# A change to a kernel

A Trainium2 kernel in Tile for eight cores. Each change is traced through the code before it is run; then its result is given, and at the end why.

## The inputs

From the reference program:

~~~python
kernel_name = 'mk_adj_ffn_d1_adj_r2_994187'
~~~

The reference program's inputs, by name, type and shape, before any split over the cores:

~~~text
x: bfloat16 [8192, 128]
adj: bfloat16 [8192, 8192]
L0_gnn_W: bfloat16 [128, 128]
L0_ffn_ln1_w: bfloat16 [128]
L0_ffn_ln2_w: bfloat16 [128]
L0_ffn_wq: bfloat16 [128, 128]
L0_ffn_wk: bfloat16 [64, 128]
L0_ffn_wv: bfloat16 [64, 128]
L0_ffn_wo: bfloat16 [128, 128]
L0_ffn_router_w: bfloat16 [8, 128]
L0_ffn_w1: bfloat16 [8, 341, 128]
L0_ffn_w2: bfloat16 [8, 128, 341]
L0_ffn_w3: bfloat16 [8, 341, 128]
~~~

## The kernel

This version passes the check below.

~~~python
from contextlib import ExitStack
import ml_dtypes
import numpy as np
import concourse.bass as bass
from concourse import mybir
F32 = mybir.dt.float32
F16 = mybir.dt.float16
BF16 = mybir.dt.bfloat16
F8 = mybir.dt.float8e4
ACTF = mybir.ActivationFunctionType
ALU = mybir.AluOpType
AXX = mybir.AxisListType.X
NT, NC, NB = 8192, 8, 8
HID, NE = 341, 8
HF = HID * NE
NK = 22
PAIRS = [(t, e) for e in range(NE) for t in range(NK) if max(128 * t, HID * e) < min(128 * t + 128, HID * e + HID)]
NP = len(PAIRS)
N_AT = 16
def input_shard_spec():
    return {}
def _tables():
    inv = 1.0 / 10000.0 ** (np.arange(0, 32, 2, dtype=np.float32) / 32)
    fr = np.outer(np.arange(NT, dtype=np.float32), inv)
    emb = np.concatenate([fr, fr], axis=-1).astype(np.float32)
    rope = np.zeros((NC, 128, NB, 2, 128), np.float32)
    for c in range(NC):
        for j, f in enumerate((np.cos, np.sin)):
            rope[c, :, :, j] = np.tile(f(emb[c::8]).T, (4, 1)).reshape(128, NB, 128)
    mask = np.zeros((NC, 128, 2, 2, 2, 32), np.float32)
    k = np.arange(128)
    key = 8 * (k % 16) + k // 16
    for c in range(NC):
        m = (key[:, None] <= 8 * np.arange(16)[None] + c).astype(np.float32)
        mask[c, :, :, 0, :, :16] = m[:, None, None]
        mask[c, :, :, 0, :, 16:] = 1.0
        mask[c, :, :, 1, :, 16:] = m[:, None, None]
    cst = np.zeros((128, NP + 2), np.float32)
    for n, (t, e) in enumerate(PAIRS):
        h = 128 * t + np.arange(128)
        cst[:, n] = 0.5 * ((h >= HID * e) & (h < HID * e + HID))
    dup = (np.arange(128) // 32) % 2
    cst[:, NP] = dup
    cst[:, NP + 1] = 1.0 - 2.0 * dup
    return rope.reshape(NC, 128, NB * 256), mask.reshape(NC, 128, 256).astype(ml_dtypes.bfloat16), cst
def _gnn_order():
    t_in = [4.3 + 1.59 * (n + 1) for n in range(4 * NB)]
    s_ok = [1e9] * NB
    free, slot, ready, left = list(range(N_AT)), {}, {}, {}
    todo = [(i, b) for i in range(NB) for b in range(NB)]
    order, t, n = [], 4.3, 0
    while n < 4 * NB or todo:
        if n < 4 * NB and t_in[n] <= t and free:
            i, q = divmod(n, 4)
            slot[i, q] = free.pop(0)
            t += 1.1
            ready[i, q] = t + 1.4
            left[i, q] = 2
            if q == 3:
                s_ok[i] = t + (7.0 if i < NB - 1 else 4.0)
            order.append(("T", i, q))
            n += 1
            continue
        for i, b in todo:
            if ready.get((i, b // 2), 1e9) <= t and s_ok[b] <= t:
                todo.remove((i, b))
                t += 0.55
                order.append(("P", i, b))
                left[i, b // 2] -= 1
                if not left[i, b // 2]:
                    free.append(slot[i, b // 2])
                break
        else:
            t += 0.05
    return order, slot
def kernel(tc, ins, outs):
    nc = tc.nc
    out = outs[0]
    rope_np, mask_np, cst_np = _tables()
    rope_d = nc.inline_tensor(rope_np, name="rope_tab")
    mask_d = nc.inline_tensor(mask_np, name="mask_tab")
    cst_d = nc.inline_tensor(cst_np, name="cst_tab")
    id_d = nc.inline_tensor(np.eye(128, dtype=np.float32), name="eye_tab")
    pid = nc.sync.partition_id()
    x_src = ins["x"][:, :].rearrange("(a p c) d -> c p a d", c=NC, p=128)[bass.ds(pid, 1)].rearrange("o p a d -> (o p) a d")
    a_src = ins["adj"][:, :].rearrange("(a p c) j -> c a p j", c=NC, p=128)[bass.ds(pid, 1)]
    rope_src = rope_d[:, :, :][bass.ds(pid, 1)].rearrange("o p (a f) -> (o p) a f", a=NB)
    out_v = out[:, :].rearrange("(a p c) d -> a p c d", p=128, c=NC)
    es = ExitStack()
    with es:
        sb = es.enter_context(tc.sbuf_pool(name="sb", bufs=1))
        wk = es.enter_context(tc.sbuf_pool(name="wk", bufs=2))
        ps = es.enter_context(tc.psum_pool(name="ps", bufs=1))
        def ps_s(shape, dt=F32, name="s"):
            return ps.tile(shape, dt, name=name, tag="s", bufs=2)
        def ps_m(shape, dt=F32, name="m"):
            return ps.tile(shape, dt, name=name, tag="m", bufs=1)
        x_bf = sb.tile([128, NB, 128], BF16, name="x_bf")
        nc.sync.dma_start(out=x_bf[:], in_=x_src)
        idf = sb.tile([128, 128], F32, name="idf")
        nc.scalar.dma_start(out=idf[:], in_=id_d[:, :])
        wg_n = sb.tile([128, 128], BF16, name="wg_n")
        nc.scalar.dma_start(out=wg_n[:], in_=ins["L0_gnn_W"][:, :])
        cst = sb.tile([128, NP + 2], F32, name="cst")
        nc.scalar.dma_start(out=cst[:], in_=cst_d[:, :])
        wq_n = sb.tile([128, 128], BF16, name="wq_n")
        nc.scalar.dma_start(out=wq_n[:], in_=ins["L0_ffn_wq"][:, :])
        wkv_n = sb.tile([128, 128], BF16, name="wkv_n")
        nc.scalar.dma_start(out=wkv_n[0:64, :], in_=ins["L0_ffn_wk"][:, :])
        nc.scalar.dma_start(out=wkv_n[64:128, :], in_=ins["L0_ffn_wv"][:, :])
        wo_n = sb.tile([128, 128], BF16, name="wo_n")
        nc.scalar.dma_start(out=wo_n[:], in_=ins["L0_ffn_wo"][:, :])
        rw_n = sb.tile([8, 128], BF16, name="rw_n")
        nc.scalar.dma_start(out=rw_n[:], in_=ins["L0_ffn_router_w"][:, :])
        ln_n = sb.tile([128, 2], BF16, name="ln_n")
        nc.scalar.dma_start(out=ln_n[:, 0:1], in_=ins["L0_ffn_ln1_w"].rearrange("(c o) -> c o", o=1))
        nc.scalar.dma_start(out=ln_n[:, 1:2], in_=ins["L0_ffn_ln2_w"].rearrange("(c o) -> c o", o=1))
        mask = sb.tile([128, 8, 32], BF16, name="mask")
        idb = sb.tile([128, 128], BF16, name="idb")
        nc.vector.tensor_copy(idb[:], idf[:])
        idh = sb.tile([128, 128], F16, name="idh")
        nc.vector.tensor_copy(idh[:], idf[:])
        mhalf = sb.tile([128, 8], F32, name="mhalf")
        nc.gpsimd.memset(mhalf[:], -0.5)
        def powm(o, i, n):
            nc.gpsimd.tensor_tensor(o, i, mhalf[:, :n], ALU.pow)
        S_all = [sb.tile([128, NC, 128], F16, name=f"S{a}") for a in range(NB)]
        S_own = [sb.tile([128, 128], F16, name=f"So{a}") for a in range(NB)]
        KV = [sb.tile([128, NC, 192], F16, name=f"KV{a}") for a in range(NB)]
        KV_own = [sb.tile([128, 192], F16, name=f"KVo{a}") for a in range(NB)]
        Kp = [sb.tile([128, 8, 128], F16, name=f"Kp{a}") for a in range(NB)]
        QT = sb.tile([128, NB, 2, 128], F16, name="QT")
        V = [sb.tile([128, 8, 2, 33], F16, name=f"V{a}") for a in range(NB)]
        for a in range(NB):
            nc.gpsimd.memset(V[a][:, :, :, 32:33], 1.0)
        dinv = sb.tile([128, NB], F32, name="dinv")
        x1 = [sb.tile([128, 128], F32, name=f"x1_{a}") for a in range(NB)]
        mvx = sb.tile([128, NB, 2], F32, name="mvx")
        rrx = sb.tile([128, NB, 2], F32, name="rrx")
        R_all = [t[:].bitcast(BF16) for t in S_all]
        lsave = sb.tile([128, NB, 4], F32, name="lsave")
        diagP = []
        for t in range(4):
            P = sb.tile([128, 2, 2, 2, 128], BF16, name=f"dP{t}")
            if t:
                nc.gpsimd.memset(P[:].rearrange("p g s h q -> p (g s h) q")[:, :, 0 : 32 * t], 0.0)
            diagP.append(P)
        shared = [t[:] for t in S_all + KV]
        cc = es.enter_context(tc.collective(replica_groups=[list(range(NC))], shared_outs=shared, sems=3 * NB))
        def allgather(dst, src, slot):
            inc = cc.remote_dma_broadcast_einops(dst, src, remote_sem=cc.sems[slot], repeat="R p f -> S p R f")
            cc.wait_inc(cc.sems[slot], inc, acquire=[dst])
        acc = [ps.tile([128, 4, 128], F32, name=f"acc{i}", tag=f"acc{i}", bufs=1) for i in range(2)]
        acc_started = [False, False]
        def acc_mm(i, lhsT, rhs):
            t = acc[i % 2]
            nc.tensor.matmul(t[:, i // 2, :], lhsT, rhs, start=not acc_started[i % 2], stop=True, skip_group_check=True)
            acc_started[i % 2] = True
        gnn = ExitStack()
        atp = gnn.enter_context(tc.sbuf_pool(name="atp", bufs=1))
        anp = gnn.enter_context(tc.sbuf_pool(name="anp", bufs=4))
        AT_slots = [atp.tile([128, 2, NC, 128], BF16, name=f"at{i}") for i in range(N_AT)]
        s32 = atp.tile([128, NB, 128], F32, name="s32")
        order, slot = _gnn_order()
        WgT = sb.tile([128, 128], BF16, name="WgT")
        pw = ps_m([128, 128], BF16)
        nc.tensor.transpose(pw[:], wg_n[:], idb[:])
        nc.vector.tensor_copy(WgT[:], pw[:])
        mv0 = sb.tile([128, NB, 2], F32, name="mv0")
        for a in range(NB):
            st = wk.tile([128, 6], F32, name="st")
            nc.vector.bn_stats(st[:], x_bf[:, a, :])
            nc.vector.bn_aggr(mv0[:, a, :], st[:])
        ve0 = sb.tile([128, NB], F32, name="ve0")
        nc.vector.tensor_scalar(ve0[:], mv0[:, :, 1], 1e-5, None, ALU.add)
        r0 = sb.tile([128, NB], F32, name="r0")
        powm(r0[:], ve0[:], NB)
        def support(a):
            ln = wk.tile([128, 128], F16, name="ln")
            nc.vector.tensor_scalar(ln[:], x_bf[:, a, :], mv0[:, a, 0:1], r0[:, a : a + 1], ALU.subtract, ALU.mult)
            pt = ps_m([128, 128], F16)
            nc.tensor.transpose(pt[:], ln[:], idh[:])
            lnT = wk.tile([128, 128], F16, name="lnT")
            nc.vector.tensor_copy(lnT[:], pt[:])
            pp = ps_m([128, 128])
            nc.tensor.matmul(pp[:], lnT[:], WgT[:], start=True, stop=True)
            nc.vector.tensor_copy(s32[:, a, :], pp[:])
        rs = {}
        def transposes(a, q):
            if q == 0:
                rs[a] = wk.tile([128, 4], F32, name="rs")
            An = anp.tile([128, 2048], BF16, name="An")
            nc.sync.dma_start(out=An[:], in_=a_src[:, a].rearrange("o p j -> (o p) j")[:, q * 2048 : q * 2048 + 2048])
            if q < 3:
                junk = wk.tile([128, 2048], BF16, name="junk", bufs=1)
                nc.scalar.activation(junk[:], An[:], ACTF.Copy, accum_out=rs[a][:, q : q + 1])
            else:
                junk = wk.tile([128, 1024], BF16, name="junk8", bufs=1)
                nc.vector.scalar_tensor_tensor(junk[:], An[:, 0:1024], 1.0, An[:, 1024:2048], ALU.mult, ALU.add, accum_out=rs[a][:, q : q + 1])
            pt = ps_s([128, 2, NC, 128], BF16)
            Av = An[:].rearrange("p (b l c) -> p b c l", b=2, c=NC)
            for b2 in range(2):
                for c in range(NC):
                    nc.tensor.transpose(pt[:, b2, c, :], Av[:, b2, c, :], idb[:])
            at = AT_slots[slot[a, q]]
            nc.vector.tensor_copy(at[:].rearrange("p b c i -> p (b c i)"), pt[:].rearrange("p b c i -> p (b c i)"))
            if q == 3:
                r3 = wk.tile([128, 1], F32, name="r3")
                nc.vector.tensor_reduce(r3[:], rs[a][:], AXX, ALU.add)
                deg = wk.tile([128, 1], F32, name="deg")
                nc.vector.tensor_scalar(deg[:], r3[:], 1.0, None, ALU.add)
                powm(dinv[:, a : a + 1], deg[:], 1)
                nc.vector.tensor_scalar(S_own[a][:], s32[:, a, :], dinv[:, a : a + 1], None, ALU.mult)
                allgather(S_all[a][:], S_own[a][:], a)
                acc_mm(a, idh[:], S_own[a][:])
        def product(i, b):
            at = AT_slots[slot[i, b // 2]]
            for c in range(NC):
                acc_mm(i, at[:, b % 2, c, :], S_all[b][:, c, :])
        lnw = sb.tile([128, 2], F32, name="lnw")
        Wn = sb.tile([128, 3, 128], BF16, name="Wn")
        Wr = sb.tile([128, 3, 128], BF16, name="Wr")
        WvT = sb.tile([128, 64], BF16, name="WvT")
        WoT = sb.tile([128, 128], BF16, name="WoT")
        RwT = sb.tile([128, 8], F32, name="RwT")
        def att_weights():
            nc.sync.dma_start(out=mask[:], in_=mask_d[:, :, :][bass.ds(pid, 1)].rearrange("o p l -> (o p) l"))
            nc.vector.tensor_copy(lnw[:], ln_n[:])
            def rot_weights(m, src):
                for u in range(2):
                    wn = Wn[:, m, :].rearrange("c (g u f d) -> c g u f d", g=2, u=2, f=2)[:, :, u]
                    wr = Wr[:, m, :].rearrange("c (g u f d) -> c g u f d", g=2, u=2, f=2)[:, :, u]
                    nc.vector.tensor_copy(wn, src)
                    nc.vector.tensor_scalar(wr[:, :, 0, :], src[:, :, 1, :], -1.0, None, ALU.mult)
                    nc.vector.tensor_copy(wr[:, :, 1, :], src[:, :, 0, :])
            pt = ps_m([128, 128], BF16)
            nc.tensor.transpose(pt[:], wq_n[:], idb[:])
            qv = pt[:].rearrange("c (g h f d) -> c h g f d", g=2, h=2, f=2)
            for h2 in range(2):
                rot_weights(h2, qv[:, h2])
            pt = ps_m([128, 128], BF16)
            nc.tensor.transpose(pt[:], wkv_n[:], idb[:])
            rot_weights(2, pt[:, 0:64].rearrange("c (g f d) -> c g f d", g=2, f=2))
            nc.vector.tensor_copy(WvT[:], pt[:, 64:128])
            pt = ps_m([128, 128], BF16)
            nc.tensor.transpose(pt[:], wo_n[:], idb[:])
            nc.vector.tensor_copy(WoT[:], pt[:])
            pt = ps_m([128, 8], BF16)
            nc.tensor.transpose(pt[:], rw_n[:], idb[0:8, 0:8])
            nc.vector.tensor_copy(RwT[:], pt[:])
        def tail(a):
            rp = wk.tile([128, 2, 128], F32, name="rp", bufs=3)
            nc.sync.dma_start(out=rp[:].rearrange("p t l -> p (t l)"), in_=rope_src[:, a])
            t1 = wk.tile([128, 128], F32, name="t1")
            nc.vector.tensor_scalar(t1[:], acc[a % 2][:, a // 2, :], dinv[:, a : a + 1], 0.0, ALU.mult, ALU.max)
            nc.vector.tensor_tensor(x1[a][:], t1[:], x_bf[:, a, :], ALU.add)
            st = wk.tile([128, 6], F32, name="st")
            nc.vector.bn_stats(st[:], x1[a][:])
            nc.vector.bn_aggr(mvx[:, a, :], st[:])
            v2 = wk.tile([128, 2], F32, name="v2")
            nc.vector.tensor_scalar(v2[:, 0:1], mvx[:, a, 1:2], 1.0 + 1e-6, 1e-11, ALU.mult, ALU.add)
            nc.vector.tensor_scalar(v2[:, 1:2], mvx[:, a, 1:2], 1e-5, None, ALU.add)
            powm(rrx[:, a, :], v2[:], 2)
            hn = wk.tile([128, 128], F32, name="hn")
            nc.vector.tensor_scalar(hn[:], x1[a][:], mvx[:, a, 0:1], rrx[:, a, 0:1], ALU.subtract, ALU.mult)
            yield
            pt = ps_m([128, 128])
            nc.tensor.transpose(pt[:], hn[:], idf[:])
            hT = wk.tile([128, 2, 128], BF16, name="hT")
            nc.vector.tensor_scalar(hT[:, 0, :], pt[:], lnw[:, 0:1], None, ALU.mult)
            nc.vector.scalar_tensor_tensor(hT[:, 1, :], pt[:], lnw[:, 0:1], hT[:, 0, :], ALU.mult, ALU.subtract)
            yield
            pn = ps_m([128, 3, 128])
            for m in range(3):
                for u in range(2):
                    nc.tensor.matmul(pn[:, m, :], Wn[:, m, :], hT[:, u, :], start=(u == 0), stop=(u == 1))
            ta = wk.tile([128, 3, 128], F32, name="ta")
            nc.vector.tensor_tensor(ta[:], pn[:], rp[:, 0:1, :].to_broadcast([128, 3, 128]), ALU.mult)
            yield
            pr = ps_m([128, 512])
            prv = pr[:, 0:384].rearrange("p (m l) -> p m l", m=3)
            for m in range(3):
                for u in range(2):
                    nc.tensor.matmul(prv[:, m, :], Wr[:, m, :], hT[:, u, :], start=(u == 0), stop=(u == 1))
            for hf in range(2):
                for u in range(2):
                    nc.tensor.matmul(pr[64 * hf : 64 * hf + 64, 384:448], WvT[:], hT[:, u, 64 * hf : 64 * hf + 64], start=(u == 0), stop=(u == 1))
            tb = wk.tile([128, 3, 128], F32, name="tb")
            nc.vector.tensor_tensor(tb[:], prv, rp[:, 1:2, :].to_broadcast([128, 3, 128]), ALU.mult)
            nc.vector.tensor_copy(KV_own[a][:, 128:192], pr[:, 384:448])
            ks = wk.tile([128, 128], F32, name="ks")
            nc.vector.tensor_tensor(ks[:], ta[:, 2, :], tb[:, 2, :], ALU.add)
            k16 = wk.tile([128, 128], F16, name="k16")
            nc.vector.tensor_scalar(k16[:], ks[:], cst[:, NP + 1 : NP + 2], None, ALU.mult)
            nc.vector.scalar_tensor_tensor(KV_own[a][:, 0:128], ks[:], cst[:, NP : NP + 1], k16[:], ALU.mult, ALU.add)
            allgather(KV[a][:], KV_own[a][:], NB + a)
            nc.vector.tensor_tensor(QT[:, a], ta[:, 0:2, :], tb[:, 0:2, :], ALU.add)
            yield
            yield
            yield
            nc.vector.tensor_copy(Kp[a][:].rearrange("p s (c r) -> p s c r", c=NC), KV[a][:, :, 0:128].rearrange("p c (s r) -> p s c r", r=16))
            vt = wk.tile([128, 4, 128], F16, name="vt")
            nc.vector.tensor_copy(vt[:].rearrange("p s (c r) -> p s c r", c=NC), KV[a][:, :, 128:192].rearrange("p c (s r) -> p s c r", r=16))
            yield
            pv = ps_m([128, 4, 128], F16)
            for t in range(4):
                nc.tensor.transpose(pv[:, t, :], vt[:, t, :], idh[:])
            for h in range(2):
                nc.vector.tensor_copy(V[a][:, 4 * h : 4 * h + 4, :, 0:32], pv[:, :, 64 * h : 64 * h + 64].rearrange("p t (g d) -> p t g d", g=2))
            yield
        late = {}
        def moe_weights():
            moe = es.enter_context(tc.sbuf_pool(name="moe", bufs=1, reuse_waits="tile"))
            mwk = es.enter_context(tc.sbuf_pool(name="mwk", bufs=2, reuse_waits="tile"))
            late["mwk"] = mwk
            late["W1T"] = W1T = moe.tile([128, NK, 128], BF16, name="W1T")
            late["W3T"] = W3T = moe.tile([128, NK, 128], BF16, name="W3T")
            late["W2T"] = W2T = moe.tile([128, NP, 128], BF16, name="W2T")
            late["R_own"] = [moe.tile([128, 128], BF16, name=f"Ro{a}") for a in range(NB)]
            wn = []
            for n in ("L0_ffn_w1", "L0_ffn_w3"):
                w = mwk.tile([128, NK, 128], BF16, name="wn", bufs=2)
                nc.gpsimd.memset(w[32:64, NK - 1, :], 0.0)
                nc.gpsimd.memset(w[64:128, NK - 1, :], 0.0)
                src = ins[n][:, :, :].rearrange("e h c -> (e h) c")
                nc.sync.dma_start(out=w[:, 0 : NK - 1, :], in_=src[0 : 128 * (NK - 1)].rearrange("(t p) c -> p t c", p=128))
                nc.sync.dma_start(out=w[0 : HF - 128 * (NK - 1), NK - 1, :], in_=src[128 * (NK - 1) :])
                wn.append(w)
            w2n = mwk.tile([128, NK * 128], BF16, name="w2n", bufs=1)
            nc.gpsimd.memset(w2n[:, HF:], 0.0)
            nc.sync.dma_start(out=w2n[:, 0:HF].rearrange("c (e h) -> c e h", e=NE), in_=ins["L0_ffn_w2"][:, :, :].rearrange("e c h -> c e h"))
            yield
            yield
            for w, WT in zip(wn, (W1T, W3T)):
                for t0 in range(0, NK, 4):
                    n = min(4, NK - t0)
                    pt = ps_m([128, 4, 128], BF16)
                    for t in range(n):
                        nc.tensor.transpose(pt[:, t, :], w[:, t0 + t, :], idb[:])
                    nc.vector.tensor_copy(WT[:, t0 : t0 + n, :], pt[:, 0:n, :])
                    yield
            for p0 in range(0, NP, 4):
                n = min(4, NP - p0)
                pt = ps_m([128, 4, 128], BF16)
                for j in range(n):
                    t = PAIRS[p0 + j][0]
                    nc.tensor.transpose(pt[:, j, :], w2n[:, 128 * t : 128 * t + 128], idb[:])
                for j in range(n):
                    nc.vector.tensor_scalar(W2T[:, p0 + j, :], pt[:, j, :], cst[:, p0 + j : p0 + j + 1], None, ALU.mult)
                yield
        fronts = {}
        def front(a):
            mwk, yb = late["mwk"], ybs[a]
            pt = ps_m([128, 128], F16)
            nc.tensor.transpose(pt[:], yb[:].rearrange("p h d -> p (h d)"), idh[:])
            yT = mwk.tile([128, 128], F16, name="yT")
            nc.vector.tensor_copy(yT[:], pt[:])
            yr = mwk.tile([128, 128], F32, name="yr")
            nc.vector.tensor_scalar(yr[:], x1[a][:], mvx[:, a, 0:1], rrx[:, a, 1:2], ALU.subtract, ALU.mult)
            yield
            po = ps_m([128, 128])
            nc.tensor.matmul(po[:], yT[:], WoT[:], start=True, stop=True)
            xa = mwk.tile([128, 128], F32, name="xa")
            nc.vector.tensor_tensor(xa[:], po[:], yr[:], ALU.add)
            sq = mwk.tile([128, 128], F32, name="sq")
            ss = mwk.tile([128, 1], F32, name="ss")
            nc.vector.scalar_tensor_tensor(sq[:], xa[:], 1.0, xa[:], ALU.mult, ALU.mult, accum_out=ss[:])
            ms = mwk.tile([128, 1], F32, name="ms")
            nc.vector.tensor_scalar(ms[:], ss[:], 1.0 / 128, 1e-6, ALU.mult, ALU.add)
            rf = mwk.tile([128, 1], F32, name="rf")
            powm(rf[:], ms[:], 1)
            base = mwk.tile([128, 128], F32, name="base")
            nc.gpsimd.tensor_tensor(base[:], xa[:], x1[a][:], ALU.add)
            fl = mwk.tile([128, 128], F32, name="fl")
            nc.vector.tensor_scalar(fl[:], xa[:], rf[:], None, ALU.mult)
            yield
            pf = ps_m([128, 128])
            nc.tensor.transpose(pf[:], fl[:], idf[:])
            fTb = mwk.tile([128, 128], F16, name="fTb")
            nc.vector.tensor_scalar(fTb[:], pf[:], lnw[:, 1:2], None, ALU.mult)
            fT = mwk.tile([128, 128], F32, name="fT")
            nc.vector.tensor_scalar(fT[:], pf[:], lnw[:, 1:2], None, ALU.mult)
            yield
            pr = ps_m([128, 8])
            nc.tensor.matmul(pr[:], fT[:], RwT[:], start=True, stop=True)
            lg = mwk.tile([128, 8], F32, name="lg")
            nc.vector.tensor_copy(lg[:], pr[:])
            m8 = mwk.tile([128, 8], F32, name="m8")
            nc.vector.max(m8[:], lg[:])
            nm = mwk.tile([128, 1], F32, name="nm")
            nc.vector.tensor_scalar(nm[:], m8[:, 0:1], -1.0, None, ALU.mult)
            yield
            ex = mwk.tile([128, 8], F32, name="ex")
            Z = mwk.tile([128, 1], F32, name="Z")
            nc.scalar.activation(ex[:], lg[:], ACTF.Exp, bias=nm[:], accum_out=Z[:])
            em = mwk.tile([128, 8], F32, name="em")
            s2_ = mwk.tile([128, 1], F32, name="s2_")
            nc.vector.scalar_tensor_tensor(em[:], lg[:], m8[:, 1:2], ex[:], ALU.is_ge, ALU.mult, accum_out=s2_[:])
            den = mwk.tile([128, 1], F32, name="den")
            nc.vector.scalar_tensor_tensor(den[:], Z[:], 1e-9, s2_[:], ALU.mult, ALU.add)
            rd = mwk.tile([128, 1], F32, name="rd")
            nc.vector.reciprocal(rd[:], den[:])
            gt = mwk.tile([128, 8], F32, name="gt")
            nc.vector.tensor_scalar(gt[:], em[:], rd[:], None, ALU.mult)
            fronts[a] = fTb, gt, base
            yield
        def experts(a):
            mwk, W1T, W3T, W2T, R_own = (late[n] for n in ("mwk", "W1T", "W3T", "W2T", "R_own"))
            fTb, gt, base = fronts[a]
            hh = [mwk.tile([128, 2, 128], BF16, name="hh", bufs=NK) for _ in range(NK // 2)]
            def act_part(n, h):
                th = mwk.tile([128, 2, 128], F32, name="th")
                nc.scalar.activation(th[:], h[:, 0:2], ACTF.Tanh, scale=0.5)
                qq = mwk.tile([128, 2, 128], F32, name="qq")
                nc.vector.scalar_tensor_tensor(qq[:], th[:], 1.0, h[:, 0:2], ALU.add, ALU.mult)
                nc.vector.tensor_tensor(hh[n][:], qq[:], h[:, 2:4], ALU.mult)
            pend = None
            for n in range(NK // 2):
                h = ps.tile([128, 4, 128], F32, name="h13", tag=f"acc{n % 2}", bufs=1)
                for j in range(2):
                    nc.tensor.matmul(h[:, j, :], W1T[:, 2 * n + j, :], fTb[:], start=True, stop=True)
                for j in range(2):
                    nc.tensor.matmul(h[:, 2 + j, :], W3T[:, 2 * n + j, :], fTb[:], start=True, stop=True)
                if pend:
                    act_part(*pend)
                pend = (n, h)
                yield
            act_part(*pend)
            yield
            prev = base
            for half in range(2):
                pm = ps_m([128, 4, 128])
                for e4 in range(4):
                    mine = [k for k in range(NP) if PAIRS[k][1] == 4 * half + e4]
                    for k in mine:
                        t = PAIRS[k][0]
                        nc.tensor.matmul(pm[:, e4, :], hh[t // 2][:, t % 2, :], W2T[:, k, :], start=(k == mine[0]), stop=(k == mine[-1]))
                for e4 in range(4):
                    e = half * 4 + e4
                    nxt = R_own[a] if e == NE - 1 else mwk.tile([128, 128], F32, name="mo")
                    nc.vector.scalar_tensor_tensor(nxt[:], pm[:, e4, :], gt[:, e : e + 1], prev[:], ALU.mult, ALU.add)
                    prev = nxt
                yield
            allgather(R_all[a], R_own[a][:], 2 * NB + a)
            nc.sync.dma_start(out=out_v[a], in_=R_all[a])
        SC = float(32.0**-0.5)
        def scores(a, s0):
            diag = s0 >= 8 * a
            q0 = 16 * (s0 - 8 * a) if diag else 0
            sc = ps_s([128, 2, 2, 2, 128])
            for s2 in range(2):
                s = s0 + s2
                for g in range(2):
                    gs = slice(64 * g, 64 * g + 64)
                    nc.tensor.matmul(sc[:, g, s2, :, q0:], Kp[s // 8][gs, s % 8, :], QT[gs, a, :, q0:], start=True, stop=True)
            P = diagP[q0 // 32] if diag else wk.tile([128, 2, 2, 2, 128], BF16, name="P", bufs=3)
            Pf = P[:].rearrange("p g s h q -> p (g s h) q")
            nc.scalar.activation(Pf[:, :, q0:], sc[:].rearrange("p g s h q -> p (g s h) q")[:, :, q0:], ACTF.Exp, scale=SC)
            if diag:
                nc.vector.tensor_tensor(Pf[:, :, q0 : q0 + 32], Pf[:, :, q0 : q0 + 32], mask[:], ALU.mult)
            return P
        ybs = {}
        cur = {}
        def values(a, s0, P):
            if s0 == 0:
                cur["O"] = ps.tile([128, 4, 33], F32, name="O", tag="o", bufs=1)
            O = cur["O"]
            for s2 in range(2):
                s = s0 + s2
                for g in range(2):
                    for h2 in range(2):
                        nc.tensor.matmul(
                            O[:, 2 * g + h2, :], P[:, g, s2, h2, :], V[s // 8][:, s % 8, g, :],
                            start=(s == 0 and g == 0 and h2 == 0), stop=True, skip_group_check=True,
                        )
            if s0 == 8 * a + 6:
                nc.vector.tensor_copy(lsave[:, a, :], O[:, :, 32])
                rl = wk.tile([128, 4], F32, name="rl")
                nc.vector.reciprocal(rl[:], lsave[:, a, :])
                yb = wk.tile([128, 4, 32], F16, name="yb", bufs=NB)
                nc.vector.tensor_tensor(yb[:], O[:, :, 0:32], rl[:].rearrange("p (h o) -> p h o", o=1).to_broadcast([128, 4, 32]), ALU.mult)
                ybs[a] = yb
        pos = 0
        emitted_tails = set()
        gens = []
        left = {i: NB for i in range(NB)}
        def gnn_step():
            nonlocal pos
            k, i, j = order[pos]
            if k == "T":
                transposes(i, j)
            else:
                product(i, j)
                left[i] -= 1
                if not left[i]:
                    gens.append(("tail", i, tail(i)))
            if pos in (3, 7, 11, 15, 19, 23, 27):
                support(1 + pos // 4)
            if pos == 30:
                att_weights()
            pos += 1
        def advance(kind):
            done = False
            for item in [it for it in gens if it[0] == kind]:
                done = True
                try:
                    next(item[2])
                except StopIteration:
                    gens.remove(item)
                    if kind == "tail":
                        emitted_tails.add(item[1])
                    else:
                        ended.add((kind, item[1]))
            return done
        ended = set()
        started = set()
        def start(kind, i, make):
            if (kind, i) not in started:
                started.add((kind, i))
                gens.append((kind, i, make()))
        def backlog():
            if pos < len(order):
                gnn_step()
            advance("tail")
        def post_step():
            if len(emitted_tails) < NB:
                return
            if ("w", 0) not in started:
                gnn.close()
                start("w", 0, moe_weights)
            advance("w")
            if ("w", 0) not in ended:
                return
            for a in range(NB):
                if a in ybs and (a == 0 or ("front", a - 1) in ended) and (a < 2 or ("experts", a - 2) in ended):
                    start("front", a, lambda: front(a))
                if ("front", a) in ended and (a == 0 or ("experts", a - 1) in ended):
                    start("experts", a, lambda: experts(a))
            advance("front")
            advance("experts")
        support(0)
        while 0 not in emitted_tails:
            backlog()
        quanta = [(a, s0) for a in range(NB) for s0 in range(0, 8 * a + 8, 2)]
        pend = []
        for a, s0 in quanta:
            while a not in emitted_tails:
                backlog()
            P = scores(a, s0)
            if len(pend) == 2:
                values(*pend.pop(0))
            pend.append((a, s0, P))
            for _ in range(2):
                backlog()
                post_step()
        for p in pend:
            values(*p)
        while ("experts", NB - 1) not in ended:
            post_step()
~~~

## The check

Each version is built for the chip and then run in the instruction-level simulator with its race detector on. The run must end, and the outputs must be finite and agree with the reference within bounds. A version can fail by a data race, a semaphore race, a deadlock, NaN or inf, wrong values, a read of memory that it has not written, or a refusal by the build. The simulator fills memory that was never written with NaN and refuses most reads of bytes that still belong to an earlier tile. Tile gives a tile its slot at its first write; tiles of one tag take their slots in the order in which the code first writes them, while other ready work may be reordered; a deadlock over slots is found when the kernel is built.

## Change 1, to the kernel above

~~~diff
--- before.py
+++ after.py
@@ -178,10 +178,12 @@
         def support(a):
             ln = wk.tile([128, 128], F16, name="ln")
             nc.vector.tensor_scalar(ln[:], x_bf[:, a, :], mv0[:, a, 0:1], r0[:, a : a + 1], ALU.subtract, ALU.mult)
+            yield "m"
             pt = ps_m([128, 128], F16)
             nc.tensor.transpose(pt[:], ln[:], idh[:])
             lnT = wk.tile([128, 128], F16, name="lnT")
             nc.vector.tensor_copy(lnT[:], pt[:])
+            yield "m"
             pp = ps_m([128, 128])
             nc.tensor.matmul(pp[:], lnT[:], WgT[:], start=True, stop=True)
             nc.vector.tensor_copy(s32[:, a, :], pp[:])
@@ -204,16 +206,18 @@
                     nc.tensor.transpose(pt[:, b2, c, :], Av[:, b2, c, :], idb[:])
             at = AT_slots[slot[a, q]]
             nc.vector.tensor_copy(at[:].rearrange("p b c i -> p (b c i)"), pt[:].rearrange("p b c i -> p (b c i)"))
-            if q == 3:
-                r3 = wk.tile([128, 1], F32, name="r3")
-                nc.vector.tensor_reduce(r3[:], rs[a][:], AXX, ALU.add)
-                deg = wk.tile([128, 1], F32, name="deg")
-                nc.vector.tensor_scalar(deg[:], r3[:], 1.0, None, ALU.add)
-                powm(dinv[:, a : a + 1], deg[:], 1)
-                nc.vector.tensor_scalar(S_own[a][:], s32[:, a, :], dinv[:, a : a + 1], None, ALU.mult)
-                allgather(S_all[a][:], S_own[a][:], a)
-                acc_mm(a, idh[:], S_own[a][:])
+        def degrees(a):
+            r3 = wk.tile([128, 1], F32, name="r3")
+            nc.vector.tensor_reduce(r3[:], rs[a][:], AXX, ALU.add)
+            deg = wk.tile([128, 1], F32, name="deg")
+            nc.vector.tensor_scalar(deg[:], r3[:], 1.0, None, ALU.add)
+            powm(dinv[:, a : a + 1], deg[:], 1)
+        def send_support(a):
+            nc.vector.tensor_scalar(S_own[a][:], s32[:, a, :], dinv[:, a : a + 1], None, ALU.mult)
+            allgather(S_all[a][:], S_own[a][:], a)
         def product(i, b):
+            if b == i:
+                acc_mm(i, idh[:], S_own[i][:])
             at = AT_slots[slot[i, b // 2]]
             for c in range(NC):
                 acc_mm(i, at[:, b % 2, c, :], S_all[b][:, c, :])
@@ -233,25 +237,36 @@
                     nc.vector.tensor_copy(wn, src)
                     nc.vector.tensor_scalar(wr[:, :, 0, :], src[:, :, 1, :], -1.0, None, ALU.mult)
                     nc.vector.tensor_copy(wr[:, :, 1, :], src[:, :, 0, :])
+            yield "m"
             pt = ps_m([128, 128], BF16)
             nc.tensor.transpose(pt[:], wq_n[:], idb[:])
-            qv = pt[:].rearrange("c (g h f d) -> c h g f d", g=2, h=2, f=2)
+            qn = wk.tile([128, 128], BF16, name="qn", bufs=1)
+            nc.vector.tensor_copy(qn[:], pt[:])
+            yield "x"
+            qv = qn[:].rearrange("c (g h f d) -> c h g f d", g=2, h=2, f=2)
             for h2 in range(2):
                 rot_weights(h2, qv[:, h2])
+                yield "m"
             pt = ps_m([128, 128], BF16)
             nc.tensor.transpose(pt[:], wkv_n[:], idb[:])
-            rot_weights(2, pt[:, 0:64].rearrange("c (g f d) -> c g f d", g=2, f=2))
-            nc.vector.tensor_copy(WvT[:], pt[:, 64:128])
+            qn = wk.tile([128, 128], BF16, name="qn", bufs=1)
+            nc.vector.tensor_copy(qn[:], pt[:])
+            yield "x"
+            rot_weights(2, qn[:, 0:64].rearrange("c (g f d) -> c g f d", g=2, f=2))
+            nc.vector.tensor_copy(WvT[:], qn[:, 64:128])
+            yield "m"
             pt = ps_m([128, 128], BF16)
             nc.tensor.transpose(pt[:], wo_n[:], idb[:])
             nc.vector.tensor_copy(WoT[:], pt[:])
+            yield "m"
             pt = ps_m([128, 8], BF16)
             nc.tensor.transpose(pt[:], rw_n[:], idb[0:8, 0:8])
             nc.vector.tensor_copy(RwT[:], pt[:])
         def tail(a):
             rp = wk.tile([128, 2, 128], F32, name="rp", bufs=3)
             nc.sync.dma_start(out=rp[:].rearrange("p t l -> p (t l)"), in_=rope_src[:, a])
-            t1 = wk.tile([128, 128], F32, name="t1")
+            yield "x"
+            t1 = wk.tile([128, 128], F32, name="t1", bufs=1)
             nc.vector.tensor_scalar(t1[:], acc[a % 2][:, a // 2, :], dinv[:, a : a + 1], 0.0, ALU.mult, ALU.max)
             nc.vector.tensor_tensor(x1[a][:], t1[:], x_bf[:, a, :], ALU.add)
             st = wk.tile([128, 6], F32, name="st")
@@ -261,22 +276,23 @@
             nc.vector.tensor_scalar(v2[:, 0:1], mvx[:, a, 1:2], 1.0 + 1e-6, 1e-11, ALU.mult, ALU.add)
             nc.vector.tensor_scalar(v2[:, 1:2], mvx[:, a, 1:2], 1e-5, None, ALU.add)
             powm(rrx[:, a, :], v2[:], 2)
+            yield "x"
             hn = wk.tile([128, 128], F32, name="hn")
             nc.vector.tensor_scalar(hn[:], x1[a][:], mvx[:, a, 0:1], rrx[:, a, 0:1], ALU.subtract, ALU.mult)
-            yield
+            yield "m"
             pt = ps_m([128, 128])
             nc.tensor.transpose(pt[:], hn[:], idf[:])
             hT = wk.tile([128, 2, 128], BF16, name="hT")
             nc.vector.tensor_scalar(hT[:, 0, :], pt[:], lnw[:, 0:1], None, ALU.mult)
             nc.vector.scalar_tensor_tensor(hT[:, 1, :], pt[:], lnw[:, 0:1], hT[:, 0, :], ALU.mult, ALU.subtract)
-            yield
+            yield "m"
             pn = ps_m([128, 3, 128])
             for m in range(3):
                 for u in range(2):
                     nc.tensor.matmul(pn[:, m, :], Wn[:, m, :], hT[:, u, :], start=(u == 0), stop=(u == 1))
             ta = wk.tile([128, 3, 128], F32, name="ta")
             nc.vector.tensor_tensor(ta[:], pn[:], rp[:, 0:1, :].to_broadcast([128, 3, 128]), ALU.mult)
-            yield
+            yield "m"
             pr = ps_m([128, 512])
             prv = pr[:, 0:384].rearrange("p (m l) -> p m l", m=3)
             for m in range(3):
@@ -295,19 +311,18 @@
             nc.vector.scalar_tensor_tensor(KV_own[a][:, 0:128], ks[:], cst[:, NP : NP + 1], k16[:], ALU.mult, ALU.add)
             allgather(KV[a][:], KV_own[a][:], NB + a)
             nc.vector.tensor_tensor(QT[:, a], ta[:, 0:2, :], tb[:, 0:2, :], ALU.add)
-            yield
-            yield
-            yield
+            yield "w"
+            yield "w"
+            yield "x"
             nc.vector.tensor_copy(Kp[a][:].rearrange("p s (c r) -> p s c r", c=NC), KV[a][:, :, 0:128].rearrange("p c (s r) -> p s c r", r=16))
             vt = wk.tile([128, 4, 128], F16, name="vt")
             nc.vector.tensor_copy(vt[:].rearrange("p s (c r) -> p s c r", c=NC), KV[a][:, :, 128:192].rearrange("p c (s r) -> p s c r", r=16))
-            yield
+            yield "m"
             pv = ps_m([128, 4, 128], F16)
             for t in range(4):
                 nc.tensor.transpose(pv[:, t, :], vt[:, t, :], idh[:])
             for h in range(2):
                 nc.vector.tensor_copy(V[a][:, 4 * h : 4 * h + 4, :, 0:32], pv[:, :, 64 * h : 64 * h + 64].rearrange("p t (g d) -> p t g d", g=2))
-            yield
         late = {}
         def moe_weights():
             moe = es.enter_context(tc.sbuf_pool(name="moe", bufs=1, reuse_waits="tile"))
@@ -329,8 +344,8 @@
             w2n = mwk.tile([128, NK * 128], BF16, name="w2n", bufs=1)
             nc.gpsimd.memset(w2n[:, HF:], 0.0)
             nc.sync.dma_start(out=w2n[:, 0:HF].rearrange("c (e h) -> c e h", e=NE), in_=ins["L0_ffn_w2"][:, :, :].rearrange("e c h -> c e h"))
-            yield
-            yield
+            yield "w"
+            yield "m"
             for w, WT in zip(wn, (W1T, W3T)):
                 for t0 in range(0, NK, 4):
                     n = min(4, NK - t0)
@@ -338,7 +353,7 @@
                     for t in range(n):
                         nc.tensor.transpose(pt[:, t, :], w[:, t0 + t, :], idb[:])
                     nc.vector.tensor_copy(WT[:, t0 : t0 + n, :], pt[:, 0:n, :])
-                    yield
+                    yield "m"
             for p0 in range(0, NP, 4):
                 n = min(4, NP - p0)
                 pt = ps_m([128, 4, 128], BF16)
@@ -347,7 +362,7 @@
                     nc.tensor.transpose(pt[:, j, :], w2n[:, 128 * t : 128 * t + 128], idb[:])
                 for j in range(n):
                     nc.vector.tensor_scalar(W2T[:, p0 + j, :], pt[:, j, :], cst[:, p0 + j : p0 + j + 1], None, ALU.mult)
-                yield
+                yield "m"
         fronts = {}
         def front(a):
             mwk, yb = late["mwk"], ybs[a]
@@ -357,7 +372,7 @@
             nc.vector.tensor_copy(yT[:], pt[:])
             yr = mwk.tile([128, 128], F32, name="yr")
             nc.vector.tensor_scalar(yr[:], x1[a][:], mvx[:, a, 0:1], rrx[:, a, 1:2], ALU.subtract, ALU.mult)
-            yield
+            yield "m"
             po = ps_m([128, 128])
             nc.tensor.matmul(po[:], yT[:], WoT[:], start=True, stop=True)
             xa = mwk.tile([128, 128], F32, name="xa")
@@ -369,18 +384,19 @@
             nc.vector.tensor_scalar(ms[:], ss[:], 1.0 / 128, 1e-6, ALU.mult, ALU.add)
             rf = mwk.tile([128, 1], F32, name="rf")
             powm(rf[:], ms[:], 1)
+            yield "x"
             base = mwk.tile([128, 128], F32, name="base")
             nc.gpsimd.tensor_tensor(base[:], xa[:], x1[a][:], ALU.add)
             fl = mwk.tile([128, 128], F32, name="fl")
             nc.vector.tensor_scalar(fl[:], xa[:], rf[:], None, ALU.mult)
-            yield
+            yield "m"
             pf = ps_m([128, 128])
             nc.tensor.transpose(pf[:], fl[:], idf[:])
             fTb = mwk.tile([128, 128], F16, name="fTb")
             nc.vector.tensor_scalar(fTb[:], pf[:], lnw[:, 1:2], None, ALU.mult)
             fT = mwk.tile([128, 128], F32, name="fT")
             nc.vector.tensor_scalar(fT[:], pf[:], lnw[:, 1:2], None, ALU.mult)
-            yield
+            yield "m"
             pr = ps_m([128, 8])
             nc.tensor.matmul(pr[:], fT[:], RwT[:], start=True, stop=True)
             lg = mwk.tile([128, 8], F32, name="lg")
@@ -389,7 +405,7 @@
             nc.vector.max(m8[:], lg[:])
             nm = mwk.tile([128, 1], F32, name="nm")
             nc.vector.tensor_scalar(nm[:], m8[:, 0:1], -1.0, None, ALU.mult)
-            yield
+            yield "x"
             ex = mwk.tile([128, 8], F32, name="ex")
             Z = mwk.tile([128, 1], F32, name="Z")
             nc.scalar.activation(ex[:], lg[:], ACTF.Exp, bias=nm[:], accum_out=Z[:])
@@ -403,7 +419,6 @@
             gt = mwk.tile([128, 8], F32, name="gt")
             nc.vector.tensor_scalar(gt[:], em[:], rd[:], None, ALU.mult)
             fronts[a] = fTb, gt, base
-            yield
         def experts(a):
             mwk, W1T, W3T, W2T, R_own = (late[n] for n in ("mwk", "W1T", "W3T", "W2T", "R_own"))
             fTb, gt, base = fronts[a]
@@ -429,12 +444,13 @@
             yield
             prev = base
             for half in range(2):
-                pm = ps_m([128, 4, 128])
+                pm = ps.tile([128, 4, 128], F32, name="pm", tag=f"acc{(half + 1) % 2}", bufs=1)
                 for e4 in range(4):
                     mine = [k for k in range(NP) if PAIRS[k][1] == 4 * half + e4]
                     for k in mine:
                         t = PAIRS[k][0]
                         nc.tensor.matmul(pm[:, e4, :], hh[t // 2][:, t % 2, :], W2T[:, k, :], start=(k == mine[0]), stop=(k == mine[-1]))
+                yield
                 for e4 in range(4):
                     e = half * 4 + e4
                     nxt = R_own[a] if e == NE - 1 else mwk.tile([128, 128], F32, name="mo")
@@ -456,9 +472,12 @@
             P = diagP[q0 // 32] if diag else wk.tile([128, 2, 2, 2, 128], BF16, name="P", bufs=3)
             Pf = P[:].rearrange("p g s h q -> p (g s h) q")
             nc.scalar.activation(Pf[:, :, q0:], sc[:].rearrange("p g s h q -> p (g s h) q")[:, :, q0:], ACTF.Exp, scale=SC)
-            if diag:
+            return P
+        def causal(s0, a, P):
+            if s0 >= 8 * a:
+                q0 = 16 * (s0 - 8 * a)
+                Pf = P[:].rearrange("p g s h q -> p (g s h) q")
                 nc.vector.tensor_tensor(Pf[:, :, q0 : q0 + 32], Pf[:, :, q0 : q0 + 32], mask[:], ALU.mult)
-            return P
         ybs = {}
         cur = {}
         def values(a, s0, P):
@@ -474,61 +493,74 @@
                             start=(s == 0 and g == 0 and h2 == 0), stop=True, skip_group_check=True,
                         )
             if s0 == 8 * a + 6:
+                finish.append((a, O))
+        finish = []
+        def normalise():
+            while finish:
+                a, O = finish.pop()
                 nc.vector.tensor_copy(lsave[:, a, :], O[:, :, 32])
                 rl = wk.tile([128, 4], F32, name="rl")
                 nc.vector.reciprocal(rl[:], lsave[:, a, :])
                 yb = wk.tile([128, 4, 32], F16, name="yb", bufs=NB)
                 nc.vector.tensor_tensor(yb[:], O[:, :, 0:32], rl[:].rearrange("p (h o) -> p h o", o=1).to_broadcast([128, 4, 32]), ALU.mult)
                 ybs[a] = yb
+        ended, started, gens = set(), set(), []
         pos = 0
-        emitted_tails = set()
-        gens = []
         left = {i: NB for i in range(NB)}
+        def start(kind, i, make):
+            if (kind, i) not in started:
+                started.add((kind, i))
+                gens.append([kind, i, make(), "x"])
+        def run(kinds, m=1):
+            for it in [it for it in gens if it[0] in kinds]:
+                if it[3] == "m":
+                    if not m:
+                        continue
+                    m -= 1
+                try:
+                    it[3] = next(it[2])
+                except StopIteration:
+                    gens.remove(it)
+                    ended.add((it[0], it[1]))
+            return m
+        late_steps = []
         def gnn_step():
             nonlocal pos
+            if pos == len(order):
+                return False
             k, i, j = order[pos]
-            if k == "T":
-                transposes(i, j)
-            else:
+            pos += 1
+            if k == "P":
                 product(i, j)
                 left[i] -= 1
                 if not left[i]:
-                    gens.append(("tail", i, tail(i)))
-            if pos in (3, 7, 11, 15, 19, 23, 27):
-                support(1 + pos // 4)
-            if pos == 30:
-                att_weights()
-            pos += 1
-        def advance(kind):
-            done = False
-            for item in [it for it in gens if it[0] == kind]:
-                done = True
-                try:
-                    next(item[2])
-                except StopIteration:
-                    gens.remove(item)
-                    if kind == "tail":
-                        emitted_tails.add(item[1])
-                    else:
-                        ended.add((kind, item[1]))
-            return done
-        ended = set()
-        started = set()
-        def start(kind, i, make):
-            if (kind, i) not in started:
-                started.add((kind, i))
-                gens.append((kind, i, make()))
-        def backlog():
-            if pos < len(order):
-                gnn_step()
-            advance("tail")
-        def post_step():
-            if len(emitted_tails) < NB:
+                    start("tail", i, lambda: tail(i))
+                return True
+            transposes(i, j)
+            for a in range(NB):
+                if a < 2 or ("sup", a - 2) in ended:
+                    start("sup", a, lambda: support(a))
+            if ("sup", NB - 1) in ended:
+                start("attw", 0, att_weights)
+            run(("sup", "attw"))
+            todo, late_steps[:] = list(late_steps), []
+            for f in todo:
+                f()
+            if j == 3:
+                degrees(i)
+                if i == NB - 1:
+                    send_support(i)
+                else:
+                    late_steps.append(lambda: send_support(i))
+            return True
+        def tails():
+            return all(("tail", i) in ended for i in range(NB))
+        def posts():
+            if not tails():
                 return
             if ("w", 0) not in started:
                 gnn.close()
                 start("w", 0, moe_weights)
-            advance("w")
             if ("w", 0) not in ended:
                 return
             for a in range(NB):
@@ -536,24 +568,33 @@
                     start("front", a, lambda: front(a))
                 if ("front", a) in ended and (a == 0 or ("experts", a - 1) in ended):
                     start("experts", a, lambda: experts(a))
-            advance("front")
-            advance("experts")
-        support(0)
-        while 0 not in emitted_tails:
-            backlog()
+        es.enter_context(tc.manual_schedule(engines={mybir.EngineType.PE, mybir.EngineType.Activation, mybir.EngineType.DVE, mybir.EngineType.Pool, mybir.EngineType.SP}))
+        while ("tail", 0) not in ended:
+            gnn_step()
+            run(("tail",))
         quanta = [(a, s0) for a in range(NB) for s0 in range(0, 8 * a + 8, 2)]
         pend = []
         for a, s0 in quanta:
-            while a not in emitted_tails:
-                backlog()
+            while ("tail", a) not in ended:
+                gnn_step()
+                run(("tail",))
             P = scores(a, s0)
+            posts()
+            run(("tail", "w", "front"))
+            normalise()
+            gnn_step()
+            run(("experts",))
+            if pend:
+                causal(*pend[-1])
             if len(pend) == 2:
-                values(*pend.pop(0))
-            pend.append((a, s0, P))
-            for _ in range(2):
-                backlog()
-                post_step()
-        for p in pend:
-            values(*p)
+                s_, a_, P_ = pend.pop(0)
+                values(a_, s_, P_)
+            pend.append((s0, a, P))
+        causal(*pend[-1])
+        for s_, a_, P_ in pend:
+            values(a_, s_, P_)
+        normalise()
         while ("experts", NB - 1) not in ended:
-            post_step()
+            posts()
+            run(("w", "front"))
+            run(("experts",))
~~~

### Trace

1. Hunks in order.
- `support` becomes a generator with two `yield "m"`; it touches wk tags ln and lnT, PSUM tag m and s32.
- The `q == 3` block is split into `degrees` and `send_support`; the S_own matmul moves into `product` at `b == i`.
- `att_weights` becomes a generator. The q and kv transposes pass through a new wk tile `qn` (bufs=1).
- `tail` gets labelled yields, two new ones, and t1 with bufs=1; its last yield goes. moe_weights and front get labels, and front gets a new yield.
- `pm` moves from tag m to tags acc1 and acc0.
- The mask multiply moves to `causal`; the O evacuation moves to `normalise`.
- `run(kinds, m=1)` replaces `advance`: one item in state "m" per call.
- `tc.manual_schedule(engines={PE, Activation, DVE, Pool, SP})` is entered before the loops.

2. Are supports written before they are sent? Each T step calls `run(("sup", "attw"))` with one "m". T1 runs the first part of sup0 and sup1. T2 and T3 finish sup0, T4 and T5 sup1, so sup k ends at T step 2k+3 and sup7 at T17. `send_support(a)` runs in T step 4a+5 (a=7: in T32). For a=0 that is T5 against T3; for a=7, T32 against T17. Closed by these counts; `if a < 2 or ("sup", a - 2) in ended` keeps ln and lnT within two live tiles.

3. Does att_weights finish in time? It starts at T18 and has eight parts, one per T step, so it ends at T25. No tail starts before T32, since P(i,7) needs `s_ok[7]`. Wn, Wr, WvT and lnw are therefore written before any tail reads them. In `qn`, both halves are read by rot_weights before the second tile's first write. No fault.

4. Can a product read S_all[b] before the deferred send? The send comes at the next T after T(b,3), while P(.,b) waits about 7 µs. Running `_gnn_order` by hand with n counted from 0: n=3 ends near 11.8, P(0,0) comes after n=8. Slots run out first at n=19: n=19 ends near 38.2, n=20 near 39.85, s_ok[4] is 45.2. n=23 ends near 45.35, s_ok[5] is 52.35, n=24 starts near 48.65. n=27 ends near 55.8, s_ok[6] is 62.8, n=28 starts near 56.35. Every send precedes its products, and the `b == i` matmul follows its S_own write.

5. When do tails start? n=31 ends near 62.95, so s_ok[7] is near 66.95. The products then are (0,6) to (4,6), (5,2), (5,3), (5,4). When s_ok[7] passes, the scan `for i, b in todo` takes (0,7), (1,7), (2,7), (3,7), (4,7) on five consecutive steps, because rows 0 to 4 have nothing else left. Then come (5,5), (5,6), (5,7), (6,0) and on. Rounding does not alter that: i-major order makes (0,7) to (4,7) adjacent.

6. Parts of a tail: #1 rp DMA; #2 t1, x1, v2, pow; #3 hn, then `yield "m"`; #4 (m) transpose of hn, hT; #5 (m) pn, ta; #6 (m) pr, tb, KV; #7 and #8 empty; #9 Kp, vt; #10 (m) pv. The first loop does one `gnn_step()` and one `run(("tail",))` per step.
- step 0: tail0 #1
- step 1: tail0 #2, tail1 #1
- step 2: tail0 #3 (hn0), tail1 #2, tail2 #1
- step 3: tail0 #4, tail1 #3 (hn1), tail2 #2, tail3 #1
- step 4: tail0 #5, tail2 #3 (hn2), tail3 #2, tail4 #1
- step 5: tail0 #6, tail3 #3 (hn3), tail4 #2
- step 6: tail0 #7, tail1 #4, tail4 #3 (hn4)
- step 7: tail0 #8, tail1 #5
- step 8: tail0 #9, tail1 #6
- step 9: tail0 #10, tail1 #7
- step 10: tail1 #8, tail2 #4

7. Does rp with bufs=3 block? rp3's DMA on SP waits for tail0 #6's read on DVE. Nothing in that chain waits for SP, so it clears. rp4 needs rp1, read at tail1 #6; that depends on step 8 being reached.

8. Does hn with bufs=2 block? hn2 takes hn0's slot, whose reader is the PE transpose of step 3. hn3 (DVE, step 5) needs hn1 read by tail1 #4 on PE. That transpose needs tag m from tail0's pr, whose DVE readers (tb, the V copy) stand ahead of hn3. PE's products up to there write acc[1] for i=5, whose tail reads (#2 of tail1 and tail3) also stand ahead of hn3. hn3 gets its slot.

9. hn4 is written by DVE in step 6 by `nc.vector.tensor_scalar(hn[:], x1[a][:], ...)`. The two slots hold hn2 and hn3. hn2's reader is `nc.tensor.transpose(pt[:], hn[:], idf[:])` in tail2 #4, step 10; hn3's is later. On PE, step 10 stands behind tail1 #6 of step 8, whose `pr = ps_m([128, 512])` needs the single m bank. That bank holds tail1's pn until `nc.vector.tensor_tensor(ta[:], pn[:], ...)` of step 7, and this DVE instruction stands behind hn4 in code order.

10. The cycle: DVE hn4 → slot of hn2 → PE transpose of tail2 → behind PE pr of tail1 → m bank → DVE ta of tail1 → behind DVE hn4. The Trainium skill's PSUM page describes the VectorE queue as strict FIFO, with TensorE matmuls starting in program order, so neither engine passes its head. Could the builder reorder? `manual_schedule` lists DVE and PE; its body is not printed. It is read here as code order per engine, which is what its name implies. Under free scheduling, as before the change, ta could go ahead of hn4. Before the change there was also no "m" budget: `advance("tail")` moved every tail each step, so hn2 was transposed one step after its write.

11. Remaining places. `causal(*pend[-1])` gets (s0, a, P), matching its signature, and runs before that quantum's values. `normalise` runs after the next scores and before values of quantum (a+1, 0), which is popped later, so O with bufs=1 is read in time. `pm` in half 0 takes acc1 and in half 1 acc0; the last h13 (n=10, acc0) is read by the last act_part before half 1. No earlier fault appears there.

12. Weighing: the deferred sends and generator parts keep their data order. The hn cycle follows from fixed start steps and is independent of timing, so it is met at build, before any simulation. What remains uncertain is only the exact meaning of `manual_schedule`. The forecast is a deadlock over the hn slots and the m bank.

Verdict before the run: it deadlocks (chance of passing: 12 in 100).

### Result

The version deadlocked.

~~~text
concourse.bass_interp.DeadlockException: Deadlock detected!
Tile rp_1593 (needed by I-1594, InstDMACopy from kernel.py::267) is waiting for a slot of tag 'rp' (without tag= or offset=, a tile's tag is its name) of pool 'wk' (bufs=3); all of that tag's slots are held by rp_1513, rp_1535, rp_1562.
Tile m_1683 (needed by I-1684, InstMatmult from kernel.py::300) is waiting for a slot of tag 'm' (without tag= or offset=, a tile's tag is its name) of pool 'ps' (bufs=1); all of that tag's slots are held by m_1661.
Tile hn_1651 (needed by I-1652, InstTensorScalarPtr from kernel.py::281) is waiting for a slot of tag 'hn' (without tag= or offset=, a tile's tag is its name) of pool 'wk' (bufs=2); all of that tag's slots are held by hn_1581, hn_1626.
If the tiles on a line above must be live at the same time, raise bufs= for their tag or give some of them another tag.
Core 0, ins I-1669, InstTensorTensor from kernel.py::294 deadlocked waiting for instruction I-1652, InstTensorScalarPtr from kernel.py::281 to start in instruction I-1669
Core 0, ins I-1671, InstDMACopy from kernel.py::267 deadlocked waiting for instruction I-1594, InstDMACopy from kernel.py::267 to start in instruction I-1671
Core 0, ins I-1680, InstTensorCopy from kernel.py::317 deadlocked waiting for instruction I-1669, InstTensorTensor from kernel.py::294 to start in instruction I-1680
Core 0, ins I-1682, InstTensorCopy from kernel.py::319 deadlocked waiting for instruction I-1680, InstTensorCopy from kernel.py::317 to start in instruction I-1682
Core 0, ins I-1685, InstMatmult from kernel.py::300 deadlocked waiting for instruction I-1684, InstMatmult from kernel.py::300 to start in instruction I-1685
Core 0, ins I-1686, InstMatmult from kernel.py::300 deadlocked waiting for instruction I-1685, InstMatmult from kernel.py::300 to start in instruction I-1686
Core 0, ins I-1688, InstMatmult from kernel.py::300 deadlocked waiting for instruction I-1687, InstMa
~~~

## Trying a fix

Steps 9 and 10 found it: hn_1651 is tail 4's, its slots held by hn_1581 (tail 2) and hn_1626 (tail 3); I-1669 is tail 1's ta, m_1661 its pn, m_1683 its pr. A repair must keep younger tails from writing hn ahead of their turn, without more SBUF.

~~~diff
--- before.py
+++ after.py
@@ -277,5 +277,5 @@
             nc.vector.tensor_scalar(v2[:, 1:2], mvx[:, a, 1:2], 1e-5, None, ALU.add)
             powm(rrx[:, a, :], v2[:], 2)
-            yield "x"
+            yield "m"
             hn = wk.tile([128, 128], F32, name="hn")
             nc.vector.tensor_scalar(hn[:], x1[a][:], mvx[:, a, 0:1], rrx[:, a, 0:1], ALU.subtract, ALU.mult)
~~~

The hn part now needs the single turn, and `run` serves the oldest tail first, so no younger tail writes hn before an older one is transposed; two slots suffice. No space is added, and the pow stays apart from hn. hT, ta and vt stay within two live tiles. The rp DMA of tail 4 still waits on SP for tail 1, whose reads need nothing behind it. The risk is a fault hidden in the later attention and expert phases. Chance of passing: 83 in 100.

The patched version passed the check.

The run confirms that one label closes the deadlock for the check; the patched version was not run on a chip. It cures the fault: `hn` keeps two slots and its write now takes a turn. It gives up younger tails' early `hn` writes and costs each tail a fifth turn. The `rp` DMA still takes no turn and is bounded only by its three slots. "A repair must keep younger tails from writing hn" is too strong: more slots were not tried, nor was SBUF shown full.

## Why change 1 failed

The deciding rule is the slot count, in the code, together with the per-engine code order: a write that waits for a slot must not stand, on its own engine, ahead of an instruction that the slot's reader depends on. The message shows that order for DVE. The body of `manual_schedule` is not printed.

Before change 1, `advance("tail")` moved every tail each step, so the transpose followed the `hn` write by one step.

On a chip. The build stops while the instructions are being ordered, so no program exists and nothing reaches a chip.

The trace in hindsight. The forecast was right, by the right cause. Steps 6, 9 and 10 decided it, and recounting the ids from the code's order agrees with their tails. I-1671 is tail 5's rp DMA, in the same step as (5,7), after tail 1's `ta`; step 6 leaves tail 5 out of its rows from step 7 on. Its step 10 row also lies outside the first loop, which ends when tail 0 ends in step 9: tail 2's transpose comes in the first `run` after `scores(0, 0)`. Neither changes the cycle.

Step 10 rested on the unprinted body of `manual_schedule`; the message settles that doubt for DVE. It also bears out step 7, since rp_1593 waits on tail 1's rp, and step 8, since tail 3's `hn` got its slot. The patched version passes with the rp tag unchanged, so the rp wait was no fault of its own.

To carry over. When some parts of generators must take turns under a fixed per-engine order, count how many can stand between a tile's write and its throttled read, and compare that with the tag's `bufs`. Then check whether that read waits, through any chain, for an instruction that stands behind the blocked write on the writer's engine; here the chain runs through the slot wait on the `m` bank.
